# Order of the Pool engine's placement of the next block's projections within the software-pipelined period

A Trainium2 kernel in raw Bass, reviewed for correctness before it was run.

## The reference

~~~python
import numpy as np
import jax
import jax.numpy as jnp
def _softmax(x, axis=-1):
    return jax.nn.softmax(x, axis=axis)
def _gelu(x):
    return jax.nn.gelu(x, approximate=True)
def _silu(x):
    return jax.nn.silu(x)
def _sigmoid(x):
    return jax.nn.sigmoid(x)
def _layernorm(x, axis=-1, eps=1e-05):
    m = jnp.mean(x, axis=axis, keepdims=True)
    v = jnp.var(x, axis=axis, keepdims=True)
    return (x - m) / jnp.sqrt(v + eps)
def _scatter_add(tgt, idx, src, axis=0):
    return tgt.at[idx].add(src)
def _segment_sum(src, seg, n):
    return jax.ops.segment_sum(src, seg, n)
kernel_name = 'mk_sandwich_d1_jaxref_r4_2120cc'
def setup_inputs(seed: int=0):
    np.random.seed(seed)
    _w = jnp.asarray
    def _L0_attn_setup():
        import jax, jax.numpy as jnp
        import numpy as np
        DIM = 512
        HIDDEN = 1024
        BATCH = 4
        SEQ = 512
        key = jax.random.key(seed)
        ks = jax.random.split(key, 4)
        scale_in = 1.0 / np.sqrt(DIM)
        scale_out = 1.0 / np.sqrt(HIDDEN)
        return {'x': jax.random.normal(ks[0], (BATCH, SEQ, DIM), dtype=jnp.float32), 'W_in': jax.random.normal(ks[1], (HIDDEN, DIM), dtype=jnp.float32) * scale_in, 'b_in': jnp.zeros((HIDDEN,), dtype=jnp.float32), 'W_out': jax.random.normal(ks[2], (DIM, HIDDEN), dtype=jnp.float32) * scale_out, 'b_out': jnp.zeros((DIM,), dtype=jnp.float32), 'gamma': jnp.ones((HIDDEN,), dtype=jnp.float32), 'beta': jnp.zeros((HIDDEN,), dtype=jnp.float32)}
    _L0_attn_in = _L0_attn_setup()
    def _L0_ffn_setup():
        import jax, jax.numpy as jnp
        import numpy as np
        B, S, H, I = (1, 64, 512, 1536)
        def _quantized_matmul(x, w, scale):
            wq = w.astype(jnp.float8_e4m3fn).astype(x.dtype)
            y = jnp.einsum('bsi,io->bso', x, wq)
            return y * scale
        key = jax.random.key(seed)
        ks = jax.random.split(key, 7)
        return {'x': jax.random.normal(ks[0], (B, S, H), dtype=jnp.float32), 'gate_w': jax.random.normal(ks[1], (H, I), dtype=jnp.float32) * 0.02, 'up_w': jax.random.normal(ks[2], (H, I), dtype=jnp.float32) * 0.02, 'down_w': jax.random.normal(ks[3], (I, H), dtype=jnp.float32) * 0.02, 'gate_scale': jax.random.uniform(ks[4], (I,), dtype=jnp.float32, minval=0.5, maxval=1.5), 'up_scale': jax.random.uniform(ks[5], (I,), dtype=jnp.float32, minval=0.5, maxval=1.5), 'down_scale': jax.random.uniform(ks[6], (H,), dtype=jnp.float32, minval=0.5, maxval=1.5)}
    _L0_ffn_in = _L0_ffn_setup()
    _d = {'L0_attn_x': _L0_attn_in['x'], 'L0_attn_W_in': _L0_attn_in['W_in'], 'L0_attn_b_in': _L0_attn_in['b_in'], 'L0_attn_W_out': _L0_attn_in['W_out'], 'L0_attn_b_out': _L0_attn_in['b_out'], 'L0_attn_gamma': _L0_attn_in['gamma'], 'L0_attn_beta': _L0_attn_in['beta'], 'L0_ffn_gate_w': _L0_ffn_in['gate_w'], 'L0_ffn_up_w': _L0_ffn_in['up_w'], 'L0_ffn_down_w': _L0_ffn_in['down_w'], 'L0_ffn_gate_scale': _L0_ffn_in['gate_scale'], 'L0_ffn_up_scale': _L0_ffn_in['up_scale'], 'L0_ffn_down_scale': _L0_ffn_in['down_scale']}
    _x0 = _d['L0_attn_x']
    _d['L0_attn_x'] = jax.random.normal(jax.random.fold_in(jax.random.key(seed), 1), (2, 1024, 512), dtype=_x0.dtype)
    del _x0
    return _d
def reference(L0_attn_x, L0_attn_W_in, L0_attn_b_in, L0_attn_W_out, L0_attn_b_out, L0_attn_gamma, L0_attn_beta, L0_ffn_gate_w, L0_ffn_up_w, L0_ffn_down_w, L0_ffn_gate_scale, L0_ffn_up_scale, L0_ffn_down_scale):
    def _L0_attn_ref(x, W_in, b_in, W_out, b_out, gamma, beta):
        import jax, jax.numpy as jnp
        import numpy as np
        DIM = 512
        HIDDEN = 1024
        BATCH = 4
        SEQ = 512
        u = jnp.einsum('bsd,hd->bsh', x, W_in) + b_in
        def step(state, u_t):
            s = jnp.tanh(u_t + state * gamma + beta)
            return (s, s)
        init = jnp.zeros((x.shape[0], W_in.shape[0]), dtype=x.dtype)
        _, states = jax.lax.scan(step, init, jnp.swapaxes(u, 0, 1))
        states = jnp.swapaxes(states, 0, 1)
        y = jnp.einsum('bsh,dh->bsd', states, W_out) + b_out
        return y
    def _L0_ffn_ref(x, gate_w, up_w, down_w, gate_scale, up_scale, down_scale):
        import jax, jax.numpy as jnp
        import numpy as np
        B, S, H, I = (1, 64, 512, 1536)
        def _quantized_matmul(x, w, scale):
            wq = w.astype(jnp.float8_e4m3fn).astype(x.dtype)
            y = jnp.einsum('bsi,io->bso', x, wq)
            return y * scale
        gate = jax.nn.silu(_quantized_matmul(x, gate_w, gate_scale))
        up = _quantized_matmul(x, up_w, up_scale)
        fuse = gate * up
        return _quantized_matmul(fuse, down_w, down_scale)
    x = L0_attn_x
    x = x + _layernorm(_L0_attn_ref(_layernorm(x, axis=-1), L0_attn_W_in, L0_attn_b_in, L0_attn_W_out, L0_attn_b_out, L0_attn_gamma, L0_attn_beta), axis=-1)
    x = x + _layernorm(_L0_ffn_ref(_layernorm(x, axis=-1), L0_ffn_gate_w, L0_ffn_up_w, L0_ffn_down_w, L0_ffn_gate_scale, L0_ffn_up_scale, L0_ffn_down_scale), axis=-1)
    return x
_drawn_inputs = setup_inputs
def setup_inputs(seed=0):
    import zlib
    import numpy as np
    out = dict(_drawn_inputs(seed))
    spreads = {'L0_attn_b_in': (0.0, 0.1),
     'L0_attn_b_out': (0.0, 0.1),
     'L0_attn_gamma': (1.0, 0.2),
     'L0_attn_beta': (0.0, 0.1)}
    factors = {}
    for name, (base, spread) in spreads.items():
        noise = np.random.default_rng([zlib.crc32(name.encode()), seed]).standard_normal(out[name].shape)
        drawn = base * np.exp(spread * noise) if base else spread * noise
        out[name] = jnp.asarray(drawn.astype(out[name].dtype))
    for name, factor in factors.items():
        out[name] = (out[name] * factor).astype(out[name].dtype)
    return out
~~~

## The kernel before

This version failed with a data race:

~~~text
RaceCondition: Single-core race (core 0)
WRITE(pairs) without proper synchronization with prior op READ(pairs) which is DVE instruction #231, but this WRITE is only synchronized with DVE instructions through #230.
Prior Instruction I-2507 : DVE TensorScalarPtr wait:S[s_state]>=95 out=[dt.float32@preact_set+32:[[64, 128], [1, 32]]] in=[dt.float32@factors_set:[[32, 128], [1, 32]], 0, dt.float32@pairs_set+3040:[[4096, 128], [1, 32]]] op0=AluOpType.mult reverse0=False op1=AluOpType.add reverse1=False apply_transpose=False is_tensor_scalar_addr=False is_scalar_tensor_tensor=True is_tensor_tensor_scan=True negate_second_output=False  update:S[s_preact]++1
Current Instruction I-6250 :  PL TensorScalarPtr out=[dt.float32@pairs_set+2049:[[4096, 128], [2, 16], [32, 32]]] in=[dt.float32@u_rows_set+64:[[2048, 128], [128, 16], [1, 32]], 0, 1] op0=AluOpType.add reverse0=False op1=AluOpType.mult reverse1=False apply_transpose=False is_tensor_scalar_addr=False is_scalar_tensor_tensor=False is_tensor_tensor_scan=False negate_second_output=False  update:S[s_pairs_u]++1
~~~

~~~python
from contextlib import ExitStack
import concourse.bass as bass
from concourse import mybir
P = 128
F32 = mybir.dt.float32
F32R = mybir.dt.float32r
I32 = mybir.dt.int32
ALU = mybir.AluOpType
ACT = mybir.ActivationFunctionType
AX_X = mybir.AxisListType.X
LN_EPS = 1e-5
EXPONENT_BITS = 0x7F800000
LEAST_NORMAL = 2.0 ** -6
ROUNDING_CONSTANT = 1.5 * 2.0 ** 20
E4M3FN_OVERFLOW = 464.0
HUGE = 1e38
class Queue:
    def __init__(self):
        self.items = {"sync": [], "tensor": [], "vector": [], "scalar": [], "gpsimd": []}
        self.added = 0
    def add(self, engine, slot, emit, rank=1):
        self.added += 1
        self.items[engine].append((slot, rank, self.added, emit))
    def emit(self, engine, eng, n):
        for _, _, _, emit in sorted(self.items[engine], key=lambda item: item[:3]):
            emit(eng, n)
        take_out(eng)
TAKEN = {}
def take(eng, sem, count=1):
    seen = TAKEN.get(sem.name, (0, sem))[0] + count
    TAKEN[sem.name] = (seen, sem)
    eng.wait_ge(sem, seen)
def take_out(eng):
    for seen, sem in TAKEN.values():
        eng.sem_inc(sem, -seen)
    TAKEN.clear()
def pass_on(eng, sem):
    eng.sem_inc(sem, 1)
def recurrent_sandwich_kernel(nc, x, w_in_t, w_out_t, b_in, beta, gamma, b_out, gate_w, up_w, down_w,
                              gate_scale, up_scale, down_scale, identity, out):
    batch, seq, dim = x.shape
    hidden = w_in_t.shape[1]
    inner = gate_w.shape[1]
    KD = dim // P
    KH = hidden // P
    KI = inner // P
    T = 128
    NB = seq // T
    CH = KH * batch
    TOK = batch * T
    SLICES = 4
    TS = T // SLICES
    HALF = dim // 2
    assert T == P and TOK == 256 and dim == 512 and seq % T == 0
    x_blocks = x.rearrange("b (n t) d -> n t b d", t=T)
    out_blocks = out.rearrange("b (n t) d -> n t b d", t=T)
    with ExitStack() as ctx:
        def sb(name, shape, dt=F32):
            return ctx.enter_context(nc.sbuf_tensor(name, shape, dt))
        def ps(name, shape):
            return ctx.enter_context(nc.psum_tensor(name, shape, F32))
        def sem(name):
            return ctx.enter_context(nc.semaphore(name))
        w_in_sb = sb("w_in_sb", [P, KD, hidden])
        w_out_sb = sb("w_out_sb", [P, KH, dim])
        gate_q = sb("gate_q", [P, KD, inner], F32R)
        up_q = sb("up_q", [P, KD, inner], F32R)
        down_q = sb("down_q", [P, KI, dim], F32R)
        ident = sb("ident", [P, P])
        b_out_rows = sb("b_out_rows", [P, dim])
        down_scale_rows = sb("down_scale_rows", [P, dim])
        cols = sb("cols", [P, 3, KH])
        u_bias = sb("u_bias", [P, KH])
        gate_scale_raw = sb("gate_scale_raw", [P, KI])
        gate_scale_sb = sb("gate_scale_sb", [P, KI])
        up_scale_sb = sb("up_scale_sb", [P, KI])
        minus_half = sb("minus_half", [P, 2])
        warm = sb("warm", [P, 2])
        factors = sb("factors", [P, CH, 2])
        RAW = 3
        raw = sb("raw", [P, RAW, dim])
        rounder = sb("rounder", [P, RAW, dim])
        pieces = []
        for k in range(KD):
            for w_dram, w_q in ((gate_w, gate_q), (up_w, up_q)):
                for c in range(inner // dim):
                    pieces.append((w_dram[k * P:(k + 1) * P, c * dim:(c + 1) * dim],
                                   w_q[:, k, c * dim:(c + 1) * dim]))
        for i in range(KI):
            pieces.append((down_w[i * P:(i + 1) * P, :], down_q[:, i, :]))
        NP = len(pieces)
        peaks = sb("peaks", [P, NP])
        guard = sb("guard", [P, 4])
        x_in = sb("x_in", [P, batch, dim])
        x_norm_t = sb("x_norm_t", [P, KD, TOK])
        u_rows = sb("u_rows", [P, CH, T])
        pairs = sb("pairs", [P, T, CH, 2])
        states = sb("states", [P, CH, T])
        x_res = sb("x_res", [P, batch, dim])
        y = sb("y", [P, batch, dim])
        x1 = sb("x1", [P, batch, dim])
        x1_norm = sb("x1_norm", [P, batch, dim])
        x1_hi = sb("x1_hi", [P, KD, TOK], F32R)
        x1_lo = sb("x1_lo", [P, KD, TOK], F32R)
        NF = 3
        sigm = sb("sigm", [P, NF, TOK])
        gated = sb("gated", [P, NF, TOK])
        fused = sb("fused", [P, NF, TOK])
        fused_hi = sb("fused_hi", [P, NF, TOK], F32R)
        fused_lo = sb("fused_lo", [P, NF, TOK], F32R)
        z = sb("z", [P, batch, dim])
        stats = {w: sb(f"stats_{w}", [P, batch, 2, nc.vector.BN_STATS_DIM]) for w in "xyrz"}
        mean_var = {w: sb(f"mean_var_{w}", [P, batch, nc.vector.BN_AGGR_DIM]) for w in "xyrz"}
        var_eps = {w: sb(f"var_eps_{w}", [P, batch]) for w in "xyrz"}
        rstd = {w: sb(f"rstd_{w}", [P, batch]) for w in "xyrz"}
        preact = ps("preact", [P, 2, CH, 2])
        wide = [ps(f"wide{i}", [P, 512]) for i in range(4)]
        NG = 3
        gate_up = [ps(f"gate_up{i}", [P, 2, TOK]) for i in range(NG)]
        s_const_in = sem("s_const_in")
        s_small_in = sem("s_small_in")
        s_w_in_in = sem("s_w_in_in")
        s_w_out_in = sem("s_w_out_in")
        s_ident_in = sem("s_ident_in")
        s_raw_in = [sem(f"s_raw_in{i}") for i in range(RAW)]
        s_raw_free = [sem(f"s_raw_free{i}") for i in range(RAW)]
        s_piece_ready = sem("s_piece_ready")
        s_pool_pieces = sem("s_pool_pieces")
        s_pool_self = sem("s_pool_self")
        s_self = {w: sem(f"s_self_{w}") for w in ("x", "y", "r", "z", "fused", "pieces", "setup")}
        s_warm = sem("s_warm")
        s_setup = sem("s_setup")
        s_scale_ready = sem("s_scale_ready")
        s_quantised = sem("s_quantised")
        s_guarded = sem("s_guarded")
        s_x_in = sem("s_x_in")
        s_x_in_free = sem("s_x_in_free")
        s_mv = {w: sem(f"s_mv_{w}") for w in "xyrz"}
        s_rstd = {w: sem(f"s_rstd_{w}") for w in "xyrz"}
        s_x_norm = sem("s_x_norm")
        s_t1 = sem("s_t1")
        s_x_norm_t = sem("s_x_norm_t")
        s_x_norm_t_free = sem("s_x_norm_t_free")
        s_u_psum = sem("s_u_psum")
        s_u_rows = sem("s_u_rows")
        s_u_rows_free = sem("s_u_rows_free")
        s_pairs_u = sem("s_pairs_u")
        s_preact = sem("s_preact")
        s_state = sem("s_state")
        s_slice_done = sem("s_slice_done")
        s_slice_copied = sem("s_slice_copied")
        s_states = sem("s_states")
        s_states_free = sem("s_states_free")
        s_wide_free = [sem(f"s_wide_free{i}") for i in range(4)]
        s_gate_up_free = [sem(f"s_gate_up_free{i}") for i in range(NG)]
        s_y_psum = sem("s_y_psum")
        s_x_res = sem("s_x_res")
        s_x_res_free = sem("s_x_res_free")
        s_y_norm = sem("s_y_norm")
        s_x1 = sem("s_x1")
        s_x1_norm = sem("s_x1_norm")
        s_x1_norm_free = sem("s_x1_norm_free")
        s_t2 = sem("s_t2")
        s_x1_hi = sem("s_x1_hi")
        s_x1_split = sem("s_x1_split")
        s_x1_split_free = sem("s_x1_split_free")
        s_gate_up = sem("s_gate_up")
        s_sigm = sem("s_sigm")
        s_fused = sem("s_fused")
        s_fused_free = sem("s_fused_free")
        s_fused_split = sem("s_fused_split")
        s_fused_split_free = sem("s_fused_split_free")
        s_z_psum = sem("s_z_psum")
        s_z_norm = sem("s_z_norm")
        s_out_ready = sem("s_out_ready")
        s_out_stored = sem("s_out_stored")
        s_last_stored = sem("s_last_stored")
        def ln_stats(q, halves_at, whole_at, w, src, b):
            for half in range(2):
                def halves(eng, n, half=half):
                    eng.bn_stats(stats[w][:, b, half, :], src[:, b, half * HALF:(half + 1) * HALF]).then_inc(
                        s_self[w], 1)
                q.add("vector", halves_at[half], halves)
            def aggregate(eng, n):
                take(eng, s_self[w], 2)
                eng.bn_aggr(mean_var[w][:, b, :], stats[w][:, b, :, :].rearrange("p h s -> p (h s)")).then_inc(
                    s_mv[w], 1)
            q.add("vector", whole_at, aggregate)
            def root(eng, n):
                take(eng, s_mv[w])
                eng.tensor_scalar(var_eps[w][:, b:b + 1], mean_var[w][:, b, 1:2], LN_EPS, 1.0, ALU.add,
                                  ALU.mult).then_inc(s_pool_self, 1)
                take(eng, s_pool_self)
                eng.tensor_tensor(rstd[w][:, b:b + 1], var_eps[w][:, b:b + 1], minus_half[:, 0:1],
                                  ALU.pow).then_inc(s_rstd[w], 1)
            q.add("gpsimd", whole_at, root)
        def ln_apply(eng, w, dst, src, b):
            take(eng, s_rstd[w])
            return eng.tensor_scalar(dst[:, b, :], src[:, b, :], mean_var[w][:, b, 0:1], rstd[w][:, b:b + 1],
                                     ALU.subtract, ALU.mult)
        def setup(q):
            def loads(eng, n):
                eng.dma_start(x_in[:, :, :], x_blocks[0]).then_inc(s_x_in, 16)
                eng.dma_start(ident[:, :], identity).then_inc(s_ident_in, 16)
                eng.dma_start(cols[:, 0, :], b_in).then_inc(s_small_in, 16)
                eng.dma_start(cols[:, 1, :], beta).then_inc(s_small_in, 16)
                eng.dma_start(cols[:, 2, :], gamma).then_inc(s_small_in, 16)
                eng.dma_start(gate_scale_raw[:, :], gate_scale).then_inc(s_const_in, 16)
                eng.dma_start(up_scale_sb[:, :], up_scale).then_inc(s_const_in, 16)
                eng.dma_start(w_in_sb[:, :, :], w_in_t.rearrange("(k p) h -> p k h", p=P)).then_inc(s_w_in_in, 16)
            q.add("sync", 0, loads)
            def late_loads(eng, n):
                eng.dma_start(b_out_rows[:, :], b_out.to_broadcast([P, dim])).then_inc(s_const_in, 16)
                eng.dma_start(down_scale_rows[:, :], down_scale.to_broadcast([P, dim])).then_inc(s_const_in, 16)
                eng.dma_start(w_out_sb[:, :, :], w_out_t.rearrange("(k p) d -> p k d", p=P)).then_inc(s_w_out_in, 16)
            q.add("sync", 1, late_loads)
            def first_vector(eng, n):
                eng.memset(warm[:, :], 0.0).then_inc(s_warm, 1)
                eng.memset(factors[:, :, :], 0.0).then_inc(s_self["setup"], 1)
                eng.memset(pairs[:, 0, :, :], 0.0).then_inc(s_self["setup"], 1)
                take(eng, s_self["setup"], 2)
                pass_on(eng, s_setup)
            q.add("vector", 0, first_vector)
            def first_pool(eng, n):
                eng.memset(minus_half[:, :], -0.5).then_inc(s_pool_self, 1)
                take(eng, s_pool_self)
                take(eng, s_setup)
            q.add("gpsimd", 0, first_pool)
            def small_vector(eng, n):
                take(eng, s_small_in, 48)
                eng.tensor_tensor(u_bias[:, :], cols[:, 0, :], cols[:, 1, :], ALU.add).then_inc(s_self["setup"], 1)
                for b in range(batch):
                    eng.tensor_copy(factors[:, b:CH:batch, 1], cols[:, 2, :]).then_inc(s_self["setup"], 1)
                take(eng, s_self["setup"], 1 + batch)
                pass_on(eng, s_scale_ready)
            q.add("vector", 3, small_vector)
            def warm_up(eng, n):
                take(eng, s_warm)
                eng.activation(warm[:, 0:1], warm[:, 1:2], ACT.Sigmoid)
                take(eng, s_scale_ready)
            q.add("scalar", 0, warm_up)
        def by_pool(i):
            return i % 3 != 2
        LAST_POOL_PIECE = max(i for i in range(NP) if by_pool(i))
        def convert(q, i, slot):
            src, dst = pieces[i]
            r = i % RAW
            on_pool = by_pool(i)
            def load(eng, n):
                take(eng, s_raw_free[r])
                eng.dma_start(raw[:, r, :], src).then_inc(s_raw_in[r], 16)
            q.add("sync", slot, load)
            def binade(eng, n):
                take(eng, s_raw_in[r], 16)
                eng.tensor_scalar(rounder[:, r, :].bitcast(I32), raw[:, r, :].bitcast(I32), EXPONENT_BITS, None,
                                  ALU.bitwise_and).then_inc(s_self["pieces"], 1)
            q.add("vector", slot, binade)
            def peak(eng, n):
                eng.tensor_reduce(peaks[:, i:i + 1], raw[:, r, :], AX_X, ALU.max,
                                  apply_absolute_value=True).then_inc(s_self["pieces"], 1)
            q.add("vector", slot + 1, peak)
            def constant(eng, n):
                take(eng, s_self["pieces"], 2)
                eng.tensor_scalar(rounder[:, r, :], rounder[:, r, :], LEAST_NORMAL, ROUNDING_CONSTANT, ALU.max,
                                  ALU.mult).then_inc(s_piece_ready if on_pool else s_self["pieces"], 1)
            q.add("vector", slot + 2, constant)
            def add_constant(eng, n):
                me = s_pool_self if on_pool else s_self["pieces"]
                take(eng, s_piece_ready if on_pool else s_self["pieces"])
                eng.tensor_tensor(raw[:, r, :], raw[:, r, :], rounder[:, r, :], ALU.add).then_inc(me, 1)
            def take_off(eng, n):
                me = s_pool_self if on_pool else s_self["pieces"]
                take(eng, me)
                ins = eng.tensor_tensor(dst, raw[:, r, :], rounder[:, r, :], ALU.subtract)
                if i < NP - RAW:
                    ins.then_inc(s_raw_free[r], 1)
                else:
                    ins.then_inc(me, 1)
                    take(eng, me)
                    if i == LAST_POOL_PIECE:
                        pass_on(eng, s_pool_pieces)
            who = "gpsimd" if on_pool else "vector"
            q.add(who, slot + 3, add_constant)
            q.add(who, slot + (3 if on_pool else 4), take_off)
        def finish_weights(q, slot):
            def steps(eng, n):
                def step(ins):
                    ins.then_inc(s_self["pieces"], 1)
                    take(eng, s_self["pieces"])
                step(eng.tensor_reduce(guard[:, 0:1], peaks[:, :], AX_X, ALU.max))
                step(eng.tensor_scalar(guard[:, 1:2], guard[:, 0:1], E4M3FN_OVERFLOW, E4M3FN_OVERFLOW, ALU.max,
                                       ALU.subtract))
                step(eng.tensor_scalar(guard[:, 2:3], guard[:, 1:2], HUGE, HUGE, ALU.mult, ALU.mult))
                step(eng.tensor_scalar(guard[:, 3:4], guard[:, 2:3], 0.0, None, ALU.mult))
                step(eng.tensor_scalar(gate_scale_sb[:, :], gate_scale_raw[:, :], guard[:, 3:4], None, ALU.add))
                pass_on(eng, s_guarded)
                take(eng, s_pool_pieces)
                pass_on(eng, s_quantised)
            q.add("vector", slot, steps)
        def before(q, at, load_next, first=False):
            for b in range(batch):
                if b == 0:
                    def arrived(eng, n):
                        take(eng, s_x_in, 16)
                    q.add("vector", at["x_halves"][0][0], arrived)
                ln_stats(q, at["x_halves"][b], at["x_whole"][b], "x", x_in, b)
            for b in range(batch):
                def norm(eng, n, b=b):
                    ln_apply(eng, "x", x_in, x_in, b).then_inc(s_x_norm, 1)
                q.add("vector", at["x_norm"][b], norm)
            if load_next is not None:
                def load(eng, n):
                    take(eng, s_x_in_free)
                    if isinstance(n, int):
                        src = x_blocks[load_next(n)]
                    else:
                        src = x_blocks[bass.ds(load_next(n), 1)].rearrange("o t b d -> (o t) b d")
                    eng.dma_start(x_in[:, :, :], src).then_inc(s_x_in, 16)
                q.add("sync", at["t1_copy"][-1], load)
            for b in range(batch):
                bank = gate_up[b][:, :, :].rearrange("p v t -> p (v t)")
                def transposes(eng, n, b=b, bank=bank):
                    if first and b == 0:
                        take(eng, s_ident_in, 16)
                    take(eng, s_x_norm)
                    take(eng, s_gate_up_free[b])
                    for k in range(KD):
                        ins = eng.transpose(bank[:, k * P:(k + 1) * P], x_in[:, b, k * P:(k + 1) * P],
                                            ident[:, :])
                    ins.then_inc(s_t1, 1)
                q.add("tensor", at["t1"], transposes)
                for half in range(2):
                    def copy(eng, n, b=b, bank=bank, half=half):
                        if half == 0:
                            take(eng, s_t1)
                            if b == 0:
                                take(eng, s_x_norm_t_free)
                            if b == batch - 1:
                                pass_on(eng, s_x_in_free)
                        ks = slice(half * KD // 2, (half + 1) * KD // 2)
                        ins = eng.copy(x_norm_t[:, ks, b * P:(b + 1) * P],
                                       bank[:, half * HALF:(half + 1) * HALF].rearrange("p (k t) -> p k t", t=P))
                        if half == 1:
                            ins.then_inc(s_x_norm_t, 1)
                    q.add("scalar", at["t1_copy"][2 * b + half], copy)
            for m in range(KH // 2):
                bank = m % 2
                def project(eng, n, m=m, bank=bank):
                    if m == 0:
                        if first:
                            take(eng, s_w_in_in, 16)
                        take(eng, s_x_norm_t, batch)
                        for b in range(batch):
                            pass_on(eng, s_gate_up_free[b])
                    take(eng, s_wide_free[bank])
                    for jj in range(2):
                        j = 2 * m + jj
                        for k in range(KD):
                            ins = eng.matmul(wide[bank][:, jj * TOK:(jj + 1) * TOK],
                                             w_in_sb[:, k, j * P:(j + 1) * P], x_norm_t[:, k, :],
                                             start=(k == 0), stop=(k == KD - 1))
                    ins.then_inc(s_u_psum, 1)
                q.add("tensor", at["u"][m], project)
                for jj in range(2):
                    def add_bias(eng, n, m=m, bank=bank, jj=jj):
                        j = 2 * m + jj
                        if jj == 0:
                            take(eng, s_u_psum)
                            if m == 0:
                                take(eng, s_u_rows_free)
                            if m == KH // 2 - 1:
                                pass_on(eng, s_x_norm_t_free)
                        ins = eng.activation(u_rows[:, j * batch:(j + 1) * batch, :].rearrange("p b t -> p (b t)"),
                                             wide[bank][:, jj * TOK:(jj + 1) * TOK], ACT.Identity,
                                             bias=u_bias[:, j:j + 1])
                        if jj == 1:
                            ins.then_inc(s_wide_free[bank] if m < KH // 2 - 1 else s_u_rows, 1)
                    q.add("scalar", at["u_copy"][m] + jj, add_bias)
            def relay_u(eng, n):
                take(eng, s_u_rows)
                pass_on(eng, s_wide_free[(KH // 2 - 1) % 2])
            q.add("gpsimd", at["pairs"], relay_u)
        def place_u(q, slot, s):
            def place(eng, n):
                ts = slice(s * TS, (s + 1) * TS)
                ins = eng.tensor_scalar(pairs[:, ts, :, 1].rearrange("p t c -> p c t"), u_rows[:, :, ts], 0.0, 1.0,
                                          ALU.add, ALU.mult)
                if s < SLICES - 1:
                    ins.then_inc(s_pairs_u, 1)
                else:
                    ins.then_inc(s_pool_self, 1)
                    take(eng, s_pool_self)
                    pass_on(eng, s_pairs_u)
                    pass_on(eng, s_u_rows_free)
            q.add("gpsimd", slot, place)
        def recurrence(q):
            for t in range(T):
                def pre_activation(eng, n, t=t):
                    if t:
                        take(eng, s_state)
                    if t % TS == 0:
                        if t:
                            pass_on(eng, s_slice_done)
                        take(eng, s_pairs_u)
                    eng.tensor_tensor_scan(preact[:, t % 2, :, :].rearrange("p c k -> p (c k)"),
                                           factors[:, :, :].rearrange("p c k -> p (c k)"),
                                           pairs[:, t, :, :].rearrange("p c k -> p (c k)"), 0.0, ALU.mult,
                                           ALU.add).then_inc(s_preact, 1)
                q.add("vector", t, pre_activation, rank=-2)
                def state(eng, n, t=t):
                    if t % TS == 0:
                        take(eng, s_slice_copied)
                    take(eng, s_preact)
                    eng.activation(pairs[:, (t + 1) % T, :, 0], preact[:, t % 2, :, 1], ACT.Tanh).then_inc(s_state, 1)
                q.add("scalar", t, state, rank=-1)
            def end_vector(eng, n):
                take(eng, s_state)
                pass_on(eng, s_slice_done)
            q.add("vector", T, end_vector, rank=2)
        def copy_states(q, slot, s):
            def collect(eng, n):
                take(eng, s_slice_done)
                if s == 0:
                    take(eng, s_states_free)
                first, last = s * TS + 1, (s + 1) * TS + 1
                end = min(last, T)
                ins = eng.tensor_scalar(states[:, :, first - 1:end - 1],
                                        pairs[:, first:end, :, 0].rearrange("p t c -> p c t"), 0.0, 1.0, ALU.add,
                                        ALU.mult)
                if last > T:
                    ins = eng.tensor_scalar(states[:, :, T - 1:T],
                                            pairs[:, 0:1, :, 0].rearrange("p t c -> p c t"), 0.0, 1.0, ALU.add,
                                            ALU.mult)
                    ins.then_inc(s_pool_self, 1)
                    take(eng, s_pool_self)
                    pass_on(eng, s_states)
                    pass_on(eng, s_slice_copied)
                else:
                    ins.then_inc(s_slice_copied, 1)
            q.add("gpsimd", slot, collect)
        LAG = 2
        LATE = 3
        def down_chunk(q, i, slot):
            f = i % NF
            def products(eng, n):
                take(eng, s_fused_split)
                for b in range(batch):
                    if i == 0:
                        take(eng, s_wide_free[2 + b])
                    for part in (fused_hi, fused_lo):
                        ins = eng.matmul(wide[2 + b][:, :], part[:, f, b * P:(b + 1) * P], down_q[:, i, :],
                                         start=(i == 0 and part is fused_hi),
                                         stop=(i == KI - 1 and part is fused_lo))
                    if i == KI - 1:
                        ins.then_inc(s_z_psum, 1)
                if i < KI - 1:
                    ins.then_inc(s_fused_split_free, 1)
            q.add("tensor", slot, products)
        def after(q, at, first=False):
            def load_residual(eng, n):
                take(eng, s_x_res_free)
                if isinstance(n, int):
                    src = x_blocks[n - 1]
                else:
                    src = x_blocks[bass.ds(n - 1, 1)].rearrange("o t b d -> (o t) b d")
                eng.dma_start(x_res[:, :, :], src).then_inc(s_x_res, 16)
            q.add("sync", 0, load_residual)
            for b in range(batch):
                def project(eng, n, b=b):
                    if b == 0:
                        if first:
                            take(eng, s_w_out_in, 16)
                        take(eng, s_states)
                    take(eng, s_wide_free[b])
                    for j in range(KH):
                        ins = eng.matmul(wide[b][:, :], states[:, j * batch + b, :], w_out_sb[:, j, :],
                                         start=(j == 0), stop=(j == KH - 1))
                    ins.then_inc(s_y_psum, 1)
                q.add("tensor", at["y"][b], project)
                for half in range(2):
                    def add_bias(eng, n, b=b, half=half):
                        hs = slice(half * HALF, (half + 1) * HALF)
                        if half == 0:
                            take(eng, s_y_psum)
                            if b == batch - 1:
                                pass_on(eng, s_states_free)
                        eng.tensor_tensor(y[:, b, hs], wide[b][:, hs], b_out_rows[:, hs],
                                          ALU.add).then_inc(s_self["y"], 1)
                    q.add("vector", at["y_copy"][b] + half, add_bias)
                def free_bank(eng, n, b=b):
                    take(eng, s_self["y"], 2)
                    pass_on(eng, s_wide_free[b])
                q.add("vector", at["y_copy"][b] + 2, free_bank)
                c = at["y_copy"][b]
                ln_stats(q, (c + 2, c + 3), c + 4, "y", y, b)
                def norm(eng, n, b=b):
                    ln_apply(eng, "y", y, y, b).then_inc(s_y_norm, 1)
                q.add("vector", at["y_norm"][b], norm)
                def residual(eng, n, b=b):
                    take(eng, s_y_norm)
                    if b == 0:
                        take(eng, s_x_res, 16)
                    eng.tensor_tensor(x_res[:, b, :], y[:, b, :], x_res[:, b, :], ALU.add).then_inc(s_x1, 1)
                q.add("gpsimd", at["y_norm"][b], residual)
                def arrived(eng, n, b=b):
                    take(eng, s_x1)
                c = at["r"][b]
                q.add("vector", c, arrived)
                ln_stats(q, (c, c + 1), c + 2, "r", x_res, b)
                def norm2(eng, n, b=b):
                    take(eng, s_x1_norm_free)
                    ln_apply(eng, "r", x1_norm, x_res, b).then_inc(s_x1_norm, 1)
                q.add("vector", at["r_norm"][b], norm2)
                bank = 2 + b
                t2 = at["t2"][b]
                def transposes(eng, n, b=b, bank=bank):
                    take(eng, s_x1_norm)
                    take(eng, s_wide_free[bank])
                    for k in range(KD):
                        ins = eng.transpose(wide[bank][:, k * P:(k + 1) * P], x1_norm[:, b, k * P:(k + 1) * P],
                                            ident[:, :])
                    ins.then_inc(s_t2, 1)
                q.add("tensor", t2, transposes)
                for half in range(2):
                    ks = slice(half * KD // 2, (half + 1) * KD // 2)
                    def high(eng, n, b=b, bank=bank, half=half, ks=ks):
                        if half == 0:
                            take(eng, s_t2)
                            pass_on(eng, s_x1_norm_free)
                            if b == 0:
                                take(eng, s_x1_split_free)
                        eng.copy(x1_hi[:, ks, b * P:(b + 1) * P],
                                 wide[bank][:, half * HALF:(half + 1) * HALF].rearrange("p (k t) -> p k t", t=P)
                                 ).then_inc(s_x1_hi, 1)
                    q.add("scalar", at["t2_high"][b] + half, high)
                for half in range(2):
                    ks = slice(half * KD // 2, (half + 1) * KD // 2)
                    def low(eng, n, b=b, bank=bank, half=half, ks=ks):
                        if half == 0:
                            take(eng, s_x1_hi, 2)
                        ins = eng.tensor_tensor(
                            x1_lo[:, ks, b * P:(b + 1) * P],
                            wide[bank][:, half * HALF:(half + 1) * HALF].rearrange("p (k t) -> p k t", t=P),
                            x1_hi[:, ks, b * P:(b + 1) * P].bitcast(F32), ALU.subtract)
                        if half == 1:
                            ins.then_inc(s_x1_split, 1)
                    q.add("vector", at["t2_high"][b] + 2 + half, low)
            def keep(eng, n):
                eng.tensor_scalar(x1[:, :, :].rearrange("p b d -> p (b d)"),
                                  x_res[:, :, :].rearrange("p b d -> p (b d)"), 0.0, 1.0, ALU.add,
                                  ALU.mult).then_inc(s_pool_self, 1)
                take(eng, s_pool_self)
                pass_on(eng, s_x_res_free)
            q.add("gpsimd", at["keep"], keep)
            def gate_up_chunk(i):
                g = i % NG
                slot = at["ffn"] + 3.65 * i + 1.82 * min(max(0, i - LAG), KI - LAG - LATE)
                def products(eng, n):
                    if i == 0:
                        take(eng, s_x1_split, batch)
                        for b in range(batch):
                            pass_on(eng, s_wide_free[2 + b])
                        if first:
                            take(eng, s_quantised)
                    take(eng, s_gate_up_free[g])
                    for v, w_q in enumerate((gate_q, up_q)):
                        for k in range(KD):
                            for part in (x1_hi, x1_lo):
                                ins = eng.matmul(gate_up[g][:, v, :], w_q[:, k, i * P:(i + 1) * P], part[:, k, :],
                                                 start=(k == 0 and part is x1_hi),
                                                 stop=(k == KD - 1 and part is x1_lo))
                    ins.then_inc(s_gate_up, 1)
                q.add("tensor", slot, products)
                f = i % NF
                def sigmoid(eng, n):
                    if first and i == 0:
                        take(eng, s_guarded)
                    take(eng, s_gate_up)
                    if i == KI - 1:
                        pass_on(eng, s_x1_split_free)
                    eng.activation(sigm[:, f, :], gate_up[g][:, 0, :], ACT.Sigmoid,
                                   scale=gate_scale_sb[:, i:i + 1]).then_inc(s_sigm, 1)
                q.add("scalar", int(slot + 4.5), sigmoid)
                def silu(eng, n):
                    take(eng, s_sigm)
                    eng.scalar_tensor_tensor(out=gated[:, f, :], in0=gate_up[g][:, 0, :],
                                             scalar=gate_scale_sb[:, i:i + 1], in1=sigm[:, f, :], op0=ALU.mult,
                                             op1=ALU.mult).then_inc(s_self["fused"], 1)
                q.add("vector", int(slot + 6), silu)
                def times_up(eng, n):
                    take(eng, s_self["fused"])
                    take(eng, s_fused_free)
                    eng.scalar_tensor_tensor(out=fused[:, f, :], in0=gate_up[g][:, 1, :],
                                             scalar=up_scale_sb[:, i:i + 1], in1=gated[:, f, :], op0=ALU.mult,
                                             op1=ALU.mult).then_inc(s_fused, 1)
                q.add("vector", int(slot + 7), times_up)
                def split(eng, n):
                    take(eng, s_fused)
                    pass_on(eng, s_gate_up_free[g])
                    take(eng, s_fused_split_free)
                    eng.tensor_scalar(fused_hi[:, f, :], fused[:, f, :], 0.0, 1.0, ALU.add,
                                      ALU.mult).then_inc(s_pool_self, 1)
                    take(eng, s_pool_self)
                    eng.tensor_tensor(fused_lo[:, f, :], fused[:, f, :], fused_hi[:, f, :].bitcast(F32),
                                      ALU.subtract).then_inc(s_pool_self, 1)
                    take(eng, s_pool_self)
                    pass_on(eng, s_fused_free)
                    pass_on(eng, s_fused_split)
                q.add("gpsimd", int(slot + 7), split)
                return slot
            for i in range(KI):
                slot = gate_up_chunk(i)
                if LAG <= i < KI + LAG - LATE:
                    down_chunk(q, i - LAG, slot + 3.6)
        def tail(q, at, last=False):
            for i in range(KI - LATE, KI):
                down_chunk(q, i, at["down"])
            for b in range(batch):
                c = at["z_copy"][b]
                for half in range(2):
                    def rescale(eng, n, b=b, half=half):
                        hs = slice(half * HALF, (half + 1) * HALF)
                        if half == 0 and b == 0:
                            take(eng, s_out_stored, 16)
                        if half == 0:
                            take(eng, s_z_psum)
                            if b == batch - 1:
                                pass_on(eng, s_fused_split_free)
                        eng.tensor_tensor(z[:, b, hs], wide[2 + b][:, hs], down_scale_rows[:, hs],
                                          ALU.mult).then_inc(s_self["z"], 1)
                    q.add("vector", c + half, rescale)
                def free_bank(eng, n, b=b):
                    take(eng, s_self["z"], 2)
                    pass_on(eng, s_wide_free[2 + b])
                q.add("vector", c + 2, free_bank)
                ln_stats(q, at["z_halves"][b], at["z_whole"][b], "z", z, b)
                def norm(eng, n, b=b):
                    ln_apply(eng, "z", z, z, b).then_inc(s_z_norm, 1)
                q.add("vector", at["z_norm"][b], norm)
                def residual(eng, n, b=b):
                    take(eng, s_z_norm)
                    ins = eng.tensor_tensor(z[:, b, :], z[:, b, :], x1[:, b, :], ALU.add)
                    if b == batch - 1:
                        ins.then_inc(s_out_ready, 1)
                q.add("gpsimd", at["z_norm"][b], residual)
            def store(eng, n):
                take(eng, s_out_ready)
                if isinstance(n, int):
                    dst = out_blocks[n - 2]
                else:
                    dst = out_blocks[bass.ds(n - 2, 1)].rearrange("o t b d -> (o t) b d")
                eng.dma_start(dst, z[:, :, :]).then_inc(s_last_stored if last else s_out_stored, 16)
            q.add("sync", at["z_norm"][-1] + 1, store)
        AT_BEFORE = {"x_halves": ((0, 1), (2, 3)), "x_whole": (4, 4), "x_norm": (11, 12), "t1": 14,
                     "t1_copy": (20, 21, 22, 23), "u": (38, 45, 52, 61), "u_copy": (45, 53, 61, 69), "pairs": 71}
        AT_AFTER = {"y": (0, 16), "y_copy": (17, 38), "y_norm": (24, 45), "r": (28, 49), "r_norm": (34, 55),
                    "t2": (51, 60), "t2_high": (54, 63), "ffn": 68, "keep": 80}
        AT_TAIL = {"down": 15, "z_copy": (24, 26), "z_halves": ((30, 31), (32, 33)), "z_whole": (35, 35),
                   "z_norm": (41, 42)}
        START_BEFORE = {"x_halves": ((0, 1), (2, 3)), "x_whole": (4, 4), "x_norm": (11, 12), "t1": 20,
                        "t1_copy": (22, 23, 24, 25), "u": (26, 34, 42, 50), "u_copy": (34, 42, 50, 58), "pairs": 60}
        def period(n, scan, next_block, last_block, finished, load_next=None, pieces_at=None):
            q = Queue()
            if last_block:
                copy_states(q, 0, SLICES - 1)
            if scan:
                place_u(q, 0, SLICES - 1)
                recurrence(q)
                for s in range(SLICES - 1):
                    copy_states(q, (40, 66, 97)[s], s)
            if finished:
                tail(q, AT_TAIL, last=(n == NB + 1))
            if next_block:
                before(q, AT_BEFORE, load_next)
                for s in range(SLICES - 1):
                    place_u(q, max(AT_BEFORE["pairs"], (s + 1) * TS), s)
            if last_block:
                after(q, AT_AFTER, first=(n == 1))
            if pieces_at:
                for i, slot in pieces_at:
                    convert(q, i, slot)
            return q
        start = Queue()
        setup(start)
        before(start, START_BEFORE, lambda n: 1, first=True)
        for s in range(SLICES - 1):
            place_u(start, START_BEFORE["pairs"], s)
        EARLY = 10
        for i in range(EARLY):
            convert(start, i, 22 + 5 * i)
        def first_period():
            q = period(0, True, True, False, False, lambda n: 2)
            for i in range(EARLY, NP):
                convert(q, i, int((i - EARLY) * 4.6))
            return q
        periods = [(start, 0, 1), (first_period(), 0, 1)]
        second = period(1, True, True, True, False, lambda n: n + 2)
        second.add("vector", 0, lambda eng, n: take(eng, s_const_in, 64), rank=-3)
        finish_weights(second, 20)
        periods.append((second, 1, 1))
        periods.append((period(2, True, True, True, True, lambda n: n + 2), 2, NB - 4))
        periods.append((period(NB - 2, True, True, True, True), NB - 2, 1))
        periods.append((period(NB - 1, True, False, True, True), NB - 1, 1))
        periods.append((period(NB, False, False, True, True), NB, 1))
        periods.append((period(NB + 1, False, False, False, True), NB + 1, 1))
        def run(name, eng):
            for q, n, turns in periods:
                if turns == 1:
                    q.emit(name, eng, n)
                else:
                    with eng.Fori(n, n + turns) as turn:
                        q.emit(name, eng, turn)
        block = ctx.enter_context(nc.Block())
        @block.sync
        def _(eng):
            for s in s_raw_free + [s_x_res_free]:
                eng.sem_inc(s, 1)
            run("sync", eng)
            eng.wait_ge(s_last_stored, 16)
        @block.tensor
        def _(eng):
            for s in s_wide_free + s_gate_up_free:
                eng.sem_inc(s, 1)
            run("tensor", eng)
        @block.vector
        def _(eng):
            for s, count in ((s_x1_norm_free, batch), (s_fused_free, NF), (s_out_stored, 16)):
                eng.sem_inc(s, count)
            run("vector", eng)
        @block.scalar
        def _(eng):
            for s, count in ((s_x_norm_t_free, 1), (s_u_rows_free, 1), (s_x1_split_free, 1),
                             (s_slice_copied, SLICES)):
                eng.sem_inc(s, count)
            run("scalar", eng)
        @block.gpsimd
        def _(eng):
            for s, count in ((s_states_free, 1), (s_fused_split_free, NF)):
                eng.sem_inc(s, count)
            run("gpsimd", eng)
def kernel(**inputs):
    import numpy as _np
    import concourse.bacc as _bacc
    from concourse import mybir as _mybir
    from concourse.bass_utils import run_bass_kernel_spmd as _run
    a = {name: _np.asarray(value) for name, value in inputs.items()}
    def columns(v):
        return _np.ascontiguousarray(v.reshape(-1, P).T)
    arrays = {
        "x": a["L0_attn_x"],
        "w_in_t": a["L0_attn_W_in"].T,
        "w_out_t": a["L0_attn_W_out"].T,
        "b_in": columns(a["L0_attn_b_in"]),
        "beta": columns(a["L0_attn_beta"]),
        "gamma": columns(a["L0_attn_gamma"]),
        "b_out": a["L0_attn_b_out"].reshape(1, -1),
        "gate_w": a["L0_ffn_gate_w"],
        "up_w": a["L0_ffn_up_w"],
        "down_w": a["L0_ffn_down_w"],
        "gate_scale": columns(a["L0_ffn_gate_scale"]),
        "up_scale": columns(a["L0_ffn_up_scale"]),
        "down_scale": a["L0_ffn_down_scale"].reshape(1, -1),
        "identity": _np.eye(P, dtype=_np.float32),
    }
    arrays = {name: _np.ascontiguousarray(value) for name, value in arrays.items()}
    nc = _bacc.Bacc("TRN2", target_bir_lowering=False, num_devices=1)
    args = [nc.dram_tensor(name, v.shape, _mybir.dt.from_np(v.dtype), kind="ExternalInput").ap()
            for name, v in arrays.items()]
    shape = a["L0_attn_x"].shape
    args.append(nc.dram_tensor("out", shape, _mybir.dt.float32, kind="ExternalOutput").ap())
    recurrent_sandwich_kernel(nc, *args)
    r = _run(nc, [arrays], core_ids=[0])
    return r.results[0]["out"]
~~~

## The change

The kernel pipelines eight 128-step blocks so that each period runs one block's recurrence beside the projection of the next block and the FFN of earlier ones. The Pool engine writes the next block's projected inputs into the `pairs` slices that the running scan has already consumed, so one buffer serves successive blocks. The change gives the first three placements the explicit slots 72, 73 and 98. Each then follows both the relay of the finished projections and the collection of the matching slice's states, whose wait shows that the scan has left that slice.

~~~diff
--- before.py
+++ after.py
@@ -672,9 +672,9 @@
                 tail(q, AT_TAIL, last=(n == NB + 1))
             if next_block:
                 before(q, AT_BEFORE, load_next)
                 for s in range(SLICES - 1):
-                    place_u(q, max(AT_BEFORE["pairs"], (s + 1) * TS), s)
+                    place_u(q, (72, 73, 98)[s], s)
             if last_block:
                 after(q, AT_AFTER, first=(n == 1))
             if pieces_at:
                 for i, slot in pieces_at:
~~~

## The check

The check is the build for the chip, then a run in the instruction-level simulator with its race detector on. The run must end, and the outputs must be finite and agree with the reference within bounds. The ways it can end:

A. it passes
B. a data race: two accesses to the same memory (SBUF, PSUM or DRAM) that nothing orders, a PSUM bank conflict among them
C. a semaphore race: a wait that different increments can meet, or an increment or clear that is not ordered with a wait and can change what the wait sees
D. deadlock or hang: instructions wait on each other for ever, whether the build finds the cycle, the simulator stops, or the run times out
E. NaN or inf turns up in an output or on the way
F. wrong values: finite, but they differ from the reference by more than the check allows
G. a read of memory that was never written or still holds another tile's data, or an access out of bounds
H. the build refuses the kernel: no space, an operand or instruction that the hardware rules do not allow, or a check of the builder such as low-precision accumulation
I. the chip stops the program with an error

## The review, before the run

**`pairs`, input column (k=1).** Pool writes it in `place`; the DVE scan reads it. The wait that tells Pool that the scan has left a slice is `take(eng, s_slice_done)` in `collect`. DVE passes that token at t=32, 64, 96 and at the end, each time after `take(eng, s_state)`. The token at t=96 follows state 95, which waited on scan 95.

The reported write starts at offset 2049 (t=64, k=1) and the read at 3040 (t=95). That is slice 2, placed at slot 96 before its collection at 97.

The Pool order is now collect 0 (40), collect 1 (66), relay (71), place 0 (72), place 1 (73), collect 2 (97), place 2 (98). Slice 3 is placed at slot 0 of the next period, after collect 3. All four placements are covered. Split 5 also has slot 98 but was added later, so it comes second.

**`s_pairs_u`.** The previous period gives three increments and slot 0 gives one. The scan takes four, at t=0, 32, 64 and 96. Pool is the only producer and its order is 0, 1, 2, 3. Early increments for the next block come behind these four.

**`pairs`, state column (k=0).** ACT takes `s_slice_copied` at each slice start. The initial 4 serve period 0, and then three copies plus the late fourth serve each later period. The t=127 write to row 0 falls under the fourth token. Placement and state writes touch different elements.

**`u_rows`.** `relay_u` takes `s_u_rows` at 71, ahead of every placement. ACT overwrites only after `s_u_rows_free`, passed after slice 3's self-wait.

**Deadlock.** The failing run ended in period 0, so periods 1 to 9 need a trace.
- Chunk slots run from 68 to 120.89, with splits at 75, 78, 82, 87, 93, 98, 104, 109, 115, 120, 124 and 127.
- Gate/up chunk 3 (80.77) needs split 0 (75). Chunk 11 (120.89) needs split 8 (115).
- Split 3 (87) needs down chunk 0 (78.9). Split 11 (127) needs down chunk 8 (120.84).
- Down chunk 5 (106.25) needs split 5 (98).
- Collect 2 makes Pool wait for DVE slot 96. DVE work before that needs only earlier splits.
- No dependency points to a later slot.

**PSUM tokens.** `wide[0]` and `wide[1]` are each taken three times and returned three times per full period. `wide[2]` and `wide[3]` alternate between transposes and the down accumulation. `gate_up` returns through `project` or `split`. Each bank has one circulating token, and ACT finishes with a bank before DVE reads it.

**Other reuse.**
- `x_res`: `keep` at 80 follows split 0 at 75. Its `s_fused` wait shows Pool that DVE is past `norm2` (55), so the reload is ordered.
- `states`: collect 0 (40) takes `s_states_free`, passed at DVE slot 38 after both y products.
- `sigm`: in period 8, which has no scan, `s_gate_up_free` orders chunk i after split i-3.
- `fused_hi`, `fused_lo`: the last chunk's token comes from DVE at slot 26, ahead of the next down chunk through `s_wide_free`.
- `x1`, `z` and `y`: ordered by `s_out_stored`, `s_x1` and Pool self-waits.

**Period boundary.** `take_out` subtracts exactly what that engine waited for, so each next wait counts only unconsumed increments. `s_out_stored` starts at 16 from DVE and later receives DMA increments. The DMA page of the Trainium skill wants a DMA semaphore at zero on first use. Here the only waiter is DVE, and the first store depends on that wait, so the count stays unambiguous.

**Blocks and numerics.** The loop covers n=2..5 and loads blocks 4..7. Stores run over `n - 2` from 0 to 7. The scan factors (0, gamma) give `gamma*s + u`. Rounding with 1.5·2^20·2^e matches e4m3 spacing down to 2^-6. The hi/lo splits protect the f32r products. Layouts agree, and `states` is complete before `s_states`.

**Least trust:** periods 1 to 9, above all the orderings that rest on slot order alone, such as `keep` after split 0. The failing run did not reach them.

Chances: A 0.79, B 0.08, C 0.02, D 0.04, E 0.01, F 0.03, G 0.01, H 0.01, I 0.01.

Forecast: A

## The result

The version passed the check.

## Why

The changed line only re-sorts the Pool program. `Queue.emit` sorts by slot, rank and order of adding, so these numbers decide which Pool instruction follows which wait.

**Placement of slice 2.** Before the change the slots were 71, 71 and 96, and collection 2 stood at 97. The reported write starts at 2049 = 64·32 + 1, which is slice 2. The reported read starts at 3040 = 95·32, the last step of that slice.

The message can be counted out, taking DVE data instructions only.
- The start queue has 14 for setup and normalisation and 36 for ten pieces, so 50.
- Period 0 then adds scans 0 to 94 (95), the next block's normalisation (8), three instructions for each of pieces 10 to 30 (63), and two more for each of the seven pieces DVE finishes (14).
- The sum is 230, and #231 is the scan at t=95.

The last of the 230 is `constant` of piece 30 at slot 94. Pool takes its `s_piece_ready` at slot 95, just before the old placement at 96. Pool was therefore ordered one scan short, by a handshake that belongs to the weights.

Now placement 2 stands at 98, behind `take(eng, s_slice_done)` of collection 2. DVE passes that token at t=96 after `take(eng, s_state)`. State 95 had itself taken `s_preact` from scan 95, so every scan read of rows 64 to 95 has finished.

**The other three placements.** Placements 0 and 1 stay behind collections 0 (40) and 1 (66) and behind the relay at 71. In period 0, piece 25 also has Pool slot 72. It now falls between placements 0 and 1, which is harmless because the scan token for slice 1 was taken at 66. Slice 3 is placed at slot 0 of the next period. There `copy_states(q, 0, SLICES - 1)` is added before `place_u(q, 0, SLICES - 1)`, so the tie goes to the collection. Swapping those two calls would put the wait on the fourth token behind the placement (not run).

**Does the delay block anything?** The scan that reads placement 2 belongs to the next period, at t=64. Pool's later wait is for the token of t=96. The DVE work before that slot uses only splits that Pool reaches earlier. Split 5 also sorts at 98 but was added later, so it runs after the placement.

**Counts.** Each full period sends four `s_pairs_u` increments from Pool, for slice 3 of the current block and then slices 0 to 2 of the next, and the scan takes four. `u_rows` is overwritten only after `s_u_rows_free`, which slice 3's placement passes after its self-wait. Moving placement 2 changes neither.

**What the runs settle.** The two versions differ in this one line; the earlier one stopped on the race and this one passed. The failing run ended in period 0, so the passing run is the only one shown that reaches the later periods. In the simulator it clears their orderings as built. It does not show how much slack they have, for instance in `keep` at 80 after split 0 at 75. Moving only slice 2 and leaving the others at 71 was not run. By the sort it would leave each placement behind the same scan and relay waits.

## On a chip

The Trainium skill's page "ScalarE: Activation LUTs" gives tanh an error budget of 4 ULP and sigmoid 40 in the tables, and tanh here feeds 1024 dependent steps. Nothing shown says whether the simulator evaluates those same tables, so the error on a chip is open, as are the real engine timings.

## The review in hindsight

The forecast was right. The deciding step was to write out the Pool order, "collect 2 (97), place 2 (98)", and to tie the token of t=96 back through state 95 to scan 95. It also checked the tie with split 5 and traced the FFN chunks for a cycle.

One real gap is small. It stated "The failing run ended in period 0" without a count. Summing the DVE instructions to 230 proves it. The same sum shows that the old order came from a `s_piece_ready` handshake, so the detector's "through #230" was no sign that Pool had nearly waited for the scan. The review also passed over piece 25, which now falls between placements 0 and 1 in period 0. That does no harm.

## What to carry to other kernels

Where each engine's program is sorted separately by slot numbers, a number gives order only inside that engine. Before a slot is trusted, find the wait on that engine that proves the other engine has finished with the buffer, and check that it sorts ahead of the write. Check ties by rank and then the order of adding, and look for unrelated handshakes that nearly give the order in one period and may be absent in the others.
